# A change to a kernel

A Trainium2 kernel in raw Bass. Each change is traced through the code before it is run; then its result is given, and at the end why.

## The inputs

From the reference program:

~~~python
kernel_name = 'mk_gnn_preln_d4_gnn_r8_6a350a'
~~~

The reference program's inputs, by name, type and shape:

~~~text
x: float32 [6250, 128]
src: int32 [100000]
dst: int32 [100000]
L0_gnn_W1: float32 [3, 128, 128]
L0_gnn_b1: float32 [3, 128]
L0_gnn_W2: float32 [3, 128, 128]
L0_gnn_b2: float32 [3, 128]
L0_gnn_g: float32 [3, 2, 128]
L0_gnn_be: float32 [3, 2, 128]
L0_gnn_rm: float32 [3, 2, 128]
L0_gnn_rv: float32 [3, 2, 128]
L1_gnn_W_msg: float32 [128, 128]
L1_gnn_b_msg: float32 [128]
L1_gnn_W_att: float32 [256, 1]
L1_gnn_b_att: float32 [1]
L1_gnn_W_ih: float32 [384, 128]
L1_gnn_b_ih: float32 [384]
L1_gnn_W_hh: float32 [384, 128]
L1_gnn_b_hh: float32 [384]
L1_gnn_gamma: float32 [128]
L1_gnn_beta: float32 [128]
L2_gnn_enc_w1: float32 [128, 128]
L2_gnn_enc_b1: float32 [128]
L2_gnn_enc_w2: float32 [128, 128]
L2_gnn_enc_b2: float32 [128]
L2_gnn_conv_w: float32 [5, 128, 128]
L2_gnn_gru_wih: float32 [384, 128]
L2_gnn_gru_whh: float32 [384, 128]
L2_gnn_gru_bih: float32 [384]
L2_gnn_gru_bhh: float32 [384]
L2_gnn_dec_w1: float32 [128, 128]
L2_gnn_dec_b1: float32 [128]
L2_gnn_dec_w2: float32 [128, 128]
L2_gnn_dec_b2: float32 [128]
L3_gnn_W: float32 [128, 128]
L3_gnn_b: float32 [128]
~~~

## The kernel

This version passes the check below. Parts that the changes do not touch are left out, as marked.

~~~python
from collections import defaultdict
from contextlib import ExitStack, contextmanager
from dataclasses import dataclass
import numpy as np
import concourse.bass as bass
from concourse import mybir
F32 = mybir.dt.float32
BF16 = mybir.dt.bfloat16
U8 = mybir.dt.uint8
U16 = mybir.dt.uint16
I16 = mybir.dt.int16
F16 = mybir.dt.float16
# ... lines 13 to 19 left out
D = 128
P = 128
NB = -(-N // P)
NP = NB * P
# ... lines 24 to 28 left out
SLOTS = 7
# ... lines 30 to 32 left out
PARTS = [(0, 4), (4, 3)]
PAIR = 2 * P
NCHUNK = (NB + 1) // 2
# ... lines 36 to 38 left out
HALF_BYTES = 13 * PAIR
# ... lines 40 to 44 left out
MOST_BANKS = 7
# ... lines 46 to 54 left out
WIDE_SLOTS = 3
CUT_SLOTS = 3
HEAD = 6
TAKE_AT = 1
# ... lines 59 to 64 stand in the diff
    return half * HALF_COLS[0] - LEAD[half]
KEY_BASE = 0x20000000
PAD_KEY = 0x28000000
MAGIC = float(3 << 22)
EDGE_P, EDGE_L = 125, 800
LOG_FREE = 10
# ... lines 71 to 74 left out
TILE = 256
# ... lines 76 to 109 left out
def scratch(nc, ctx, name, shape, dt=F32):
    return ctx.enter_context(nc.sbuf_tensor(f"{name}_{nc.next_id()}", shape, dt))
class Count:
    def __init__(self, engine, sem):
        self.engine, self.sem, self.n = engine, sem, 0
    def up(self):
        self.n += 1
        return 1
class Sorter:
    def __init__(self, ch):
        self.ch, self.e = ch, ch.engine
# ... lines 121 to 124 left out
    def stage(self, source, target, bit, c0=0, c1=FREE):
# ... lines 126 to 128 left out
    def turn(self, source, target, bit, c0=0, c1=FREE, falls=True):
# ... lines 130 to 132 left out
        for n in range(2 if falls else 1):
            (a, b), (lo, hi) = runs(source, n), runs(target, n)
            turned, kept = (b, a) if n == 0 else (a, b)
# ... lines 136 to 139 left out
def sort_edges(nc, net, src, dst, many, hot, loads):
    ps = net.ps
    matrices, vectors, directs, x = loads
# ... lines 143 to 147 left out
    with ExitStack() as tmp, stage(nc, *names) as (block, s):
        def sb(name, shape, dt=F32):
            return scratch(nc, tmp, name, shape, dt)
# ... lines 151 to 156 left out
        A = [sb(f"lines{b}", [P, FREE]) for b in (0, 1)]
        B = [sb(f"columns{b}", [P, FREE]) for b in (0, 1)]
# ... lines 159 to 186 left out
        def _(e):
# ... lines 188 to 221 left out
            at = 0
# ... lines 223 to 425 left out
    ps = net.ps
# ... lines 427 to 481 left out
    ps = net.ps
# ... lines 483 to 486 left out
        def sb(name, shape, dt):
            return scratch(nc, ctx, name, shape, dt)
# ... lines 489 to 674 left out
        def sb(name, shape, dt):
            return scratch(nc, ctx, name, shape, dt)
# ... lines 677 to 688 left out
class Net:
    def __init__(self, nc, ctx):
        self.nc, self.ctx = nc, ctx
        sb = self.sb
        self.hT = sb("hT", [P, NP])
        self.xN = sb("xN", [P, NP])
        self.ident = sb("ident", [P, P])
        self.zero = sb("zero", [P, 512], BF16)
        self.eps = sb("eps", [P, 1])
        self.root_power = sb("root_power", [P, 2])
        self.ps = ctx.enter_context(nc.psum_tensor("ps", [P, 8, 512], F32))
    def use_counts(self, ctx, count, more):
        self.count, self.more = count, more
        self.aggT = scratch(self.nc, ctx, "aggT", [P, NP])
        self.hN = scratch(self.nc, ctx, "hN", [P, 2 * NP])
        self.ring = scratch(self.nc, ctx, "ring", [P, SLOTS, HALF_BYTES], U8)
    def sb(self, name, shape, dt=F32):
        return self.ctx.enter_context(self.nc.sbuf_tensor(name, shape, dt))
# ... lines 707 to 720 left out
    def rsqrt(ch, y, var, root, t):
        e = ch.engine
        e.reciprocal(y, root).then_inc(ch.sem, ch.up()); e.wait_ge(ch.sem, ch.n)
        e.tensor_tensor(t, y, y, ALU.mult).then_inc(ch.sem, ch.up()); e.wait_ge(ch.sem, ch.n)
        e.scalar_tensor_tensor(t, var, LN_EPS, t, ALU.add, ALU.mult).then_inc(ch.sem, ch.up()); e.wait_ge(ch.sem, ch.n)
        e.tensor_scalar(t, t, -0.5, 1.5, ALU.mult, ALU.add).then_inc(ch.sem, ch.up()); e.wait_ge(ch.sem, ch.n)
        e.tensor_tensor(y, y, t, ALU.mult).then_inc(ch.sem, ch.up()); e.wait_ge(ch.sem, ch.n)
    def norm(self, add, before=None):
        nc, ps = self.nc, self.ps
# ... lines 730 to 793 left out
                e.sem_inc(s["stats"])
# ... lines 795 to 834 left out
        nc, ps = self.nc, self.ps
# ... lines 836 to 883 left out
        table, row = self.count_rows(plane)
# ... lines 885 to 901 left out
        nc, ps = self.nc, self.ps
        turns = NB // SLOTS
        first = plane == 0
# ... lines 905 to 921 left out
            def run(e, body, begin=lambda half: None, end=lambda half: None):
                begin(0)
                loops = turns - 1 if first else turns
                with e.Fori(0, loops) as kk:
                    body(kk, kk, first, 0)
                if first:
                    body(turns - 1, turns - 1, False, 0)
                end(0)
                begin(1)
                with e.Fori(0, turns) as kk:
                    body(kk + turns, kk, False, 1)
                end(1)
# ... lines 934 to 1093 left out
    def dense(self, source, layers, target, first_relu=False):
        nc, ps = self.nc, self.ps
        L = len(layers)
# ... lines 1097 to 1139 left out
        nc, ps = self.nc, self.ps
# ... lines 1141 to 1207 left out
        nc, ps = self.nc, self.ps
# ... lines 1209 to 1226 left out
    def attend(self, msg, scores, source_scores, gate_room, plane=0):
        nc, ps = self.nc, self.ps
# ... lines 1229 to 1233 left out
        with ExitStack() as tmp, stage(nc, *names, credited=credited) as (block, s):
# ... lines 1235 to 1251 left out
            def _(e):
                e.wait_ge(cleared, 1)
                for half in (0, 1):
                    with e.Fori(0, turns) as kk:
                        for j in range(SLOTS):
                            n = kk * SLOTS + (half * NB + j)
                            for c, (w0, size) in enumerate(MM_CHUNKS[half]):
# ... lines 1259 to 1261 left out
                                e.activation(gate[:, w0:w0 + size], scores[:, o:o + size], ACT.Sigmoid,
                                             bias=source_scores[:, bass.ds(kk * SLOTS + j, 1)])\
# ... lines 1264 to 1317 left out
    def batch_norm(self, gamma, beta):
# ... lines 1319 to 1323 left out
        with ExitStack() as tmp, stage(nc, "passed", "dve", "stats", "root", "inv", "done") as (block, s):
            def sb(n, shape):
                return scratch(nc, tmp, n, shape)
            stats, mv = sb("bn_st", [P, parts, 6]), sb("bn_mv", [P, 2])
            root, inv, t, scale, shift = (sb(f"bn_{n}", [P, 1]) for n in ("root", "inv", "t", "scale", "shift"))
# ... lines 1329 to 1337 left out
                e.sem_inc(s["stats"])
# ... lines 1339 to 1343 left out
                e.sem_inc(s["inv"])
            @block.scalar
            def _(e):
# ... lines 1347 to 1349 left out
                with e.Fori(0, NSLAB) as i:
                    e.activation(self.hT[:, bass.ds(i * SLAB, SLAB)], self.hT[:, bass.ds(i * SLAB, SLAB)], ACT.Identity,
                                 scale=scale[:, 0:1], bias=shift[:, 0:1]).then_inc(s["done"], 1)
                e.wait_ge(s["done"], NSLAB)
    def finish(self, out):
        nc, ps = self.nc, self.ps
        with ExitStack() as tmp, stage(nc, "passed", "store", *pairs("cut"), credited=pairs("turned", "added")) as (block, s):
            part = self.pieces(tmp)
            def cols(i, u):
# ... lines 1359 to 1417 left out
@dataclass(frozen=True)
class Enter:
    gru: object
    gamma: object
# ... lines 1422 to 1427 stand in the diff
@dataclass(frozen=True)
class Chunk:
    first: int
    blocks: int
# ... lines 1432 to 1441 left out
    def cols(self):
        return slice(self.first * P, (self.first + self.blocks) * P)
    @property
    def size(self):
        return self.blocks * P
class Flow:
# ... lines 1448 to 1454 stand in the diff
        self.need = [[0] * NB for _ in layers]
        made = 0
        ahead = HEAD if enter is None else HEAD + ENTER["source"]
        for q in range(3):
            for b, n in self.chunk_blocks(q):
                made += 1
                at = b - ahead - (enter is not None and b == 0)
                self.head.append(Chunk(b, n, -1, -1, at, -made, 0, 0, at + ahead - HEAD, made, 0))
        if enter is not None:
            ahead += 2 * len(self.head) + LAG + WIDE_SLOTS
            for j, c in enumerate(self.head):
                self.chunks.append(Chunk(c.first, c.blocks, -2, -1, 2 * j - ahead, j + 1, j % 2, int(j > 0), 0, 0, 0))
        self.before = len(self.chunks)
        for n in range(len(layers)):
            for q in range(3):
# ... lines 1470 to 1476 stand in the diff
                                             at + LAG, made, late))
        self.starting, self.turning = defaultdict(list), defaultdict(list)
        for c in self.chunks:
            self.starting[c.at].append(c)
        for c in self.head + self.chunks[self.before:]:
            if c.layer + 1 < len(layers):
                if c.layer < 0 or self.kinds[c.layer] != "decode":
                    self.turning[c.product].append(c)
                    self.products = c.made
# ... lines 1486 to 1494 stand in the diff
        return self.enter.gru if c.layer < 0 else self.layers[c.layer]
    def gated_due(self, g):
        return [c for c in self.starting[g] if c.layer < 0 or self.kinds[c.layer] in ("gru", "decode")]
# ... lines 1498 to 1507 left out
    def taken(self, third, upto):
        done = [sum(len(self.takes(t)[i]) for t in range(third)) for i in (0, 1)]
        return [done[i] + sum(c < upto for c in self.takes(third)[i]) for i in (0, 1)]
    def run(self):
        net, nc, ps = self.net, self.net.nc, self.net.ps
# ... lines 1513 to 1518 stand in the diff
            "high", "hi", "lo", "wide_act", "wide_dve", "used", "summed", "took_dve", "took_act", "product", "kept",
# ... lines 1520 to 1534 stand in the diff
                bn_stats = net.hN[:, NP:NP + 6 * NB].rearrange("p (k n) -> p k n", n=6)
                inv, off, root = ([scratch(nc, tmp, f"{m}{u}", [P, 2]) for u in (0, 1)] for m in ("inv", "off", "root"))
            rows = net.ring[:, :, :].rearrange("p j f -> p (j f)")[:, 0:ROW_SLOTS * ROW_BYTES].rearrange("p (j f) -> p j f", f=ROW_BYTES)
            def source(layer, k, n=1):
# ... lines 1539 to 1544 left out
            def along(row, n):
                return row.rearrange("p (a f) -> p a f", a=1).to_broadcast([P, n, P])
# ... lines 1547 to 1551 left out
            def _(e):
# ... lines 1553 to 1555 left out
                def store(e, q):
                    blocks = self.chunk_blocks(q)
                    groups = [blocks[i:i + 1] for i in range(len(blocks))] if q == 2 else [blocks]
                    at = sum(len(self.chunk_blocks(j)) for j in range(q))
# ... lines 1560 to 1587 left out
            def _(e):
                ch = Count(e, s["pool"])
                def inverse_root(y, t, m, var):
                    e.tensor_scalar(t, var, LN_EPS, None, ALU.add).then_inc(ch.sem, ch.up()); e.wait_ge(ch.sem, ch.n)
                    e.tensor_tensor(y, t, net.root_power[:, 0:y.shape[1]], ALU.pow).then_inc(ch.sem, ch.up()); e.wait_ge(ch.sem, ch.n)
                    e.tensor_tensor(t, y, y, ALU.mult).then_inc(ch.sem, ch.up())
# ... lines 1594 to 1600 stand in the diff
                        e.tensor_tensor(bn[:, 2:3], bn[:, 2:3], bn[:, 3:4], ALU.mult).then_inc(ch.sem, ch.up()); e.wait_ge(ch.sem, ch.n)
                        e.tensor_tensor(bn[:, 5:6], bn[:, 2:3], self.enter.gamma, ALU.mult).then_inc(ch.sem, ch.up()); e.wait_ge(ch.sem, ch.n)
                        e.tensor_tensor(bn[:, 6:7], bn[:, 0:1], bn[:, 5:6], ALU.mult).then_inc(ch.sem, ch.up()); e.wait_ge(ch.sem, ch.n)
                        e.tensor_tensor(bn[:, 7:8], self.enter.beta, bn[:, 6:7], ALU.subtract).then_inc(s["factors"], 1)
                    for c in self.entering_at(g - ENTER["root"]):
                        u = c.made % 2
                        y, t, m = inv[u][:, 0:c.blocks], root[u][:, 0:c.blocks], off[u][:, 0:c.blocks]
                        e.wait_ge(s["seen"], 2 * c.made - 1)
                        if c.made > 2:
# ... lines 1610 to 1616 stand in the diff
                    if g >= CUT_SLOTS:
                        e.wait_ge(s["used"], g - CUT_SLOTS + 1)
                    e.tensor_tensor(lo[:, g % CUT_SLOTS, :], source(n, k), high[:, g % CUT_SLOTS, :].bitcast(F32), ALU.subtract)\
                        .then_inc(s["lo"], 1)
                    for c in self.due(g - CHAIN["scaled"], "decode"):
# ... lines 1622 to 1628 stand in the diff
                        e.tensor_tensor(y, y, t, ALU.mult).then_inc(ch.sem, ch.up()); e.wait_ge(ch.sem, ch.n)
                        e.tensor_tensor(m, mean, y, ALU.mult).then_inc(ch.sem, ch.up()); e.wait_ge(ch.sem, ch.n)
                        e.tensor_scalar(m, m, -1.0, None, ALU.mult).then_inc(s["scaled"], 1)
                    for c in self.due(g - CHAIN["bias"], "decode"):
                        e.wait_ge(s["kept"], c.made)
# ... lines 1634 to 1636 left out
            def _(e):
                for g in self.steps:
                    if 0 <= g < total:
# ... lines 1640 to 1643 left out
                        early = True
                        for c, (w0, size) in enumerate(SUMS[q]):
                            if early and w0 + size > BY_ACT[q]:
                                e.wait_ge(s["wide_dve"], g + 1)
                                early = False
# ... lines 1649 to 1680 left out
                    for c in self.entering_at(g - ENTER["coded"]):
# ... lines 1682 to 1684 left out
                        if c.made > 2:
                            e.wait_ge(s["entered"], c.made - 2)
                        e.matmul(ps[:, 6, 0:c.size], self.enter.dense[0][0], room[2][c.made % 2][:, 0:c.size], start=True, stop=True)\
                            .then_inc(s["coded"], 1)
                    for c in self.entering_at(g - ENTER["encoded"]):
                        e.wait_ge(s["code"], min(c.made + 1, len(self.head)))
                        if c.made > 1:
# ... lines 1692 to 1698 stand in the diff
                            if act:
                                e.wait_ge(s["took_act"], act)
                        bank = 0 if c.lane else 5
                        if c.layer >= 0 and self.kinds[c.layer] == "out":
                            if c.late > 1 + c.apart:
                                e.wait_ge(s["done"], c.late - 1 - c.apart)
# ... lines 1705 to 1710 left out
                        elif gated:
                            gru = self.step(c)
# ... lines 1713 to 1721 left out
                                .then_inc(s["gates"], 1)
                        else:
                            if c.turn > 1 + c.apart:
                                e.wait_ge(s["mid" if L > 1 else "next"], c.turn - 1 - c.apart)
# ... lines 1726 to 1731 stand in the diff
                        e.matmul(ps[:, 1 if c.lane else 6, 0:c.size], layers[c.layer][1][0], room[0][c.turn % 2][:, 0:c.size],
                                 start=True, stop=True).then_inc(s["second"], 1)
                    for c in self.due(g - CHAIN["hidden"], "decode"):
                        e.wait_ge(s["next"], c.turn)
                        e.wait_ge(s["kept"], self.products)
# ... lines 1737 to 1778 left out
            def _(e):
                for g in self.steps:
                    if 0 <= g < total:
# ... lines 1782 to 1786 left out
                        e.wait_ge(s[f"row{g % ROW_SLOTS}"], g // ROW_SLOTS * 16 + 16)
                        if g >= WIDE_SLOTS:
                            e.wait_ge(s["used"], g - WIDE_SLOTS + 1)
                        widen(e.copy, g, 0, BY_ACT[q]).then_inc(s["wide_act"], 1)
                    if g >= NB and g % NB == TAKE_AT and g // NB <= last_third:
                        take(e, g // NB - 1, self.takes(g // NB - 1)[1], "took_act")
# ... lines 1793 to 1799 stand in the diff
                            if c.turn > 2:
                                e.wait_ge(s["next"], c.turn - 2)
                            for i in (0, 1):
                                e.activation(room[i][u][:, 0:c.size], ps[:, bank, i * PAIR:i * PAIR + c.size], ACT.Sigmoid,
                                             bias=self.step(c).b_sum[i]).then_inc(s["rz"], 1)
                        else:
                            _, func, scale, bias = layers[c.layer][0]
                            e.wait_ge(s["first"], c.turn)
                            if L > 1 and c.turn > 2:
                                e.wait_ge(s["second"], c.turn - 2)
                            out = room[0][u][:, 0:c.size] if L > 1 else net.hT[:, c.cols]
                            e.activation(out, ps[:, bank, 0:c.size], func, scale=scale, bias=bias)\
# ... lines 1812 to 1818 stand in the diff
                            e.activation(room[2][u][:, 0:c.size], room[2][u][:, 0:c.size], ACT.Tanh, bias=self.step(c).b_in[2])\
                                .then_inc(s["new"], 1)
                        elif L > 1:
                            _, func, scale, bias = layers[c.layer][1]
                            e.wait_ge(s["second"], c.turn)
                            e.activation(net.hT[:, c.cols], ps[:, 1 if c.lane else 6, 0:c.size], func, scale=scale, bias=bias)\
                                .then_inc(s["next"], 1)
                    for c in self.entering_at(g - ENTER["normal"]):
# ... lines 1827 to 1829 left out
                        e.activation(room[0][c.made % 2][:, 0:c.size], net.hT[:, c.cols], ACT.Identity, scale=bn[:, 5:6],
                                     bias=bn[:, 7:8]).then_inc(s["normal"], 1)
# ... lines 1832 to 1836 left out
                    for c in self.entering_at(g - ENTER["code"]):
                        _, func, _, bias = self.enter.dense[0]
                        e.wait_ge(s["coded"], c.made)
                        if c.made > 2:
                            e.wait_ge(s["encoded"], c.made - 2)
                        e.activation(mid[c.made % 2][:, 0:c.size], ps[:, 6, 0:c.size], func, bias=bias).then_inc(s["code"], 1)
                    for c in self.entering_at(g - ENTER["entered"]):
# ... lines 1844 to 1849 stand in the diff
                            e.wait_ge(s["opened"], c.late - 2)
                        e.activation(mid[c.late % 2][:, 0:c.size], ps[:, SOURCE, 0:c.size], ACT.Relu,
                                     bias=layers[c.layer].after.first[1]).then_inc(s["relu"], 1)
                    for c in self.due(g - CHAIN["opened"], "decode"):
                        e.wait_ge(s["biased"], c.late)
                        e.activation(mid[c.late % 2][:, 0:c.size], mid[c.late % 2][:, 0:c.size], ACT.Sigmoid).then_inc(s["opened"], 1)
                    for c in self.due(g - CHAIN["kept"], "decode"):
                        u = c.late % 2
                        e.wait_ge(s["scaled"], c.late)
                        for b in range(c.blocks):
                            ins = e.activation(source(c.layer + 1, c.first + b), net.xN[:, (c.first + b) * P:(c.first + b + 1) * P],
                                               ACT.Relu, scale=inv[u][:, b:b + 1], bias=off[u][:, b:b + 1])
                        ins.then_inc(s["kept"], 1)
                    for c in self.turning[behind]:
                        if c.layer < 0 and self.enter is not None:
# ... lines 1865 to 1871 stand in the diff
                ch = Count(e, s["dve"])
                for g in self.steps:
                    if 0 <= g < total:
# ... lines 1875 to 1904 left out
                                e.tensor_tensor(h, h, new, ALU.add).then_inc(s["next"], 1)
# ... lines 1906 to 1913 left out
                                e.tensor_tensor(h, h, new, ALU.add).then_inc(s["next"], 1)
                            else:
                                e.tensor_tensor(h, h, new, ALU.add).then_inc(ch.sem, ch.up()); e.wait_ge(ch.sem, ch.n)
                                e.tensor_scalar(h, h, 0.0, None, ALU.max).then_inc(s["next"], 1)
# ... lines 1918 to 1939 left out
                            e.tensor_copy(source(0, c.first, c.blocks), ps[:, SOURCE, 0:c.size]).then_inc(s["kept"], 1)
# ... lines 1941 to 1945 left out
                    for c in self.due(g - CHAIN["scaled"], "decode"):
# ... lines 1947 to 1955 left out
                        for b in range(c.blocks):
                            e.bn_aggr(mv[u][:, b, :], stats[u][:, b, :]).then_inc(s["spread"], 1)
                    for c in self.due(g - WIDE_SLOTS, "out"):
                        x = net.xN[:, c.cols]
# ... lines 1960 to 1965 stand in the diff
                    e.wait_ge(s["done"], self.chunks[-1].late)
def program(nc, a, out):
    count = nc.dram_tensor("count", [NP, ROW], U8, kind="Internal").ap()
    more = nc.dram_tensor("more", [(PLANES - 1) * NP, ROW], U8, kind="Internal").ap()
    with ExitStack() as ctx:
        net = Net(nc, ctx)
        sb = net.sb
# ... lines 1973 to 1975 left out
        names, matrices = {}, []
        for key, blocks in (("1ih", gates(a["L1_gnn_W_ih"])), ("1hh", gates(a["L1_gnn_W_hh"])),
                            ("2e1", [a["L2_gnn_enc_w1"]]), ("2e2", [a["L2_gnn_enc_w2"]]),
                            ("2ih", gates(a["L2_gnn_gru_wih"])), ("2hh", gates(a["L2_gnn_gru_whh"])),
                            ("2d1", [a["L2_gnn_dec_w1"]]), ("2d2", [a["L2_gnn_dec_w2"]]), ("3", [a["L3_gnn_W"]])):
            names[key] = range(len(matrices), len(matrices) + len(blocks))
            matrices += blocks
        def column(v):
# ... lines 1984 to 1990 left out
        b_att = sb("b_att", [P, 1])
        b_msg = sb("b_msg", [P, D])
        w_msg = sb("w_msg", [P, D + 1])
        att_rep = sb("att_rep", [P, P])
# ... lines 1995 to 2003 left out
        directs = [(b_msg[:, :], a["L1_gnn_b_msg"].rearrange("(a f) -> a f", a=1).to_broadcast([P, D])),
                   (w_msg[:, 0:D], a["L1_gnn_W_msg"])]
        layers0, steps = 3, 5
        w12 = sb("w12", [P, layers0, 2, D])
# ... lines 2008 to 2013 stand in the diff
            vectors += [(by_layer(vec[:, 0, :])[:, :, n], v.rearrange("l f -> f l"))]
        for q, v in enumerate((a["L0_gnn_g"], a["L0_gnn_be"], a["L0_gnn_rm"], a["L0_gnn_rv"])):
# ... lines 2016 to 2025 stand in the diff
            e.tensor_tensor(bn[:, 1, :], bn[:, 1, :], vec[:, 1, :], ALU.mult).then_inc(ch.sem, ch.up()); e.wait_ge(ch.sem, ch.n)
            e.tensor_tensor(bn[:, 3, :], vec[:, 0, :], vec[:, 3, :], ALU.subtract).then_inc(ch.sem, ch.up()); e.wait_ge(ch.sem, ch.n)
            e.tensor_tensor(bn[:, 3, :], bn[:, 3, :], bn[:, 1, :], ALU.mult).then_inc(ch.sem, ch.up()); e.wait_ge(ch.sem, ch.n)
# ... lines 2029 to 2035 stand in the diff
                def _(e):
                    e.tensor_tensor(b1s[:, :], b1i[:, :], b1h[:, :], ALU.add).then_inc(s["one"], 1)
                    e.tensor_tensor(b2s[:, :], b2i[:, :], b2h[:, :], ALU.add).then_inc(s["one"], 1)
# ... lines 2039 to 2051 stand in the diff
        encoder = [(wt("2e1")[0], ACT.Relu, 1.0, e1[:, :]), (wt("2e2")[0], ACT.Identity, 1.0, e2[:, :])]
        def gated_layer():
            scores = net.hN[:, 0:NP]
            gate_room = net.hN[:, NP:NP + HALF_BYTES]
            net.norm(add=True)
            with nc.sbuf_tensor(f"msg_{nc.next_id()}", [P, NP], F32) as msg:
                net.messages(msg, w_msg[:, :], b_msg[:, :], b_att[:, 0:1], source_scores)
                net.target_scores(att_rep[:, :], scores)
                net.attend(msg, scores, source_scores, gate_room)
                if net.many_planes:
                    net.other_planes(lambda plane: net.attend(msg, scores, source_scores, gate_room, plane))
        def encode():
            net.gru(wt("1ih"), wt("1hh"), *gru_biases(b1i, b1h, b1s))
            net.batch_norm(gam[:, :], bet[:, :])
            net.norm(add=True)
            net.dense(net.hT, encoder, net.hT)
        def decode():
            net.dense(net.hT, [(wt("2d1")[0], ACT.Relu, 1.0, d1[:, :]), (wt("2d2")[0], ACT.Sigmoid, 1.0, d2[:, :])], net.hT,
# ... lines 2070 to 2081 stand in the diff
                 weights=[w_steps[:, n, :] for n in range(steps)],
                 enter=Enter(Gru(wt("1ih"), wt("1hh"), *gru_biases(b1i, b1h, b1s)), gam[:, :], bet[:, :], encoder)).run()
        flag = nc.values_load(many[0:1, 0:1], min_val=0, max_val=1)
        with nc.If(flag > 0):
# ... lines 2086 to 2116 left out
~~~

## The check

Each version is built for the chip and then run in the instruction-level simulator with its race detector on. The run must end, and the outputs must be finite and agree with the reference within bounds. A version can fail by a data race, a semaphore race, a deadlock, NaN or inf, wrong values, a read of memory that it has not written, or a refusal by the build. The simulator fills memory that was never written with NaN and refuses most reads of bytes that still belong to an earlier tile.

## Change 1, to the kernel above

~~~diff
--- before.py
+++ after.py
@@ -59,6 +59,8 @@
 LAG = 4
 CHAIN = {"hidden": 5, "decoded": 7, "relu": 8, "biased": 10, "opened": 11, "scaled": 12, "kept": 14, "bias": 17}
 STORE_AT = 15
+LEAVE = {"first": 0, "relu": 3, "second": 4, "shift": 7, "seen": 7, "root": 8, "even": 11, "turned": 12, "state": 15, "message": 16, "score": 18,
+         "sent": 19, "scored": 21}
 ENTER = {"normal": 0, "turned": 0, "added": 2, "root": 3, "even": 5, "back": 5, "plain": 7, "coded": 7, "code": 9, "encoded": 10, "entered": 12, "source": 12}
 EVERY = 4
 def first_column(half):
@@ -1422,6 +1424,15 @@
     beta: object
     dense: list
 @dataclass(frozen=True)
+class Leave:
+    first: tuple
+    second: tuple
+    message: tuple
+    target: object
+    target_scores: object
+    source_scores: object
+    messages: object
+@dataclass(frozen=True)
 class Out:
     weight: object
     out: object
@@ -1448,7 +1459,7 @@
     def __init__(self, net, layers, weights=None, add_self=False, enter=None):
         self.net, self.layers, self.weights, self.add_self, self.enter = net, layers, weights, add_self, enter
         self.gated = isinstance(layers[0], Gru)
-        self.kinds = ["dense" if isinstance(l, list) else "out" if isinstance(l, Out) else "decode" if l.after else "gru"
+        self.kinds = ["dense" if isinstance(l, list) else "leave" if isinstance(l, Leave) else "out" if isinstance(l, Out) else "decode" if l.after else "gru"
                       for l in layers]
         self.total = 3 * len(layers) * NB
         self.head, self.chunks = [], []
@@ -1470,7 +1481,8 @@
                 third = 3 * n + q
                 base, tail = (third + 1) * NB, third + 1 == 3 * len(layers)
                 for j, (b, nb) in enumerate(self.chunk_blocks(q)):
-                    at = base + (TAKE_AT + 1 + 2 * j if tail else 1 + EVERY * j)
+                    spaced = 2 if tail and self.kinds[n] != "leave" else EVERY
+                    at = base + (TAKE_AT + 1 if tail else 1) + spaced * j
                     made += n + 1 < len(layers)
                     late = 1 + sum(c.layer == n for c in self.chunks)
                     self.chunks.append(Chunk(b, nb, n, third, at, len(self.chunks) + 1, j % 2 if tail else 0, int(tail and j > 0),
@@ -1486,9 +1498,11 @@
                 for b in range(c.first, c.first + c.blocks):
                     self.need[c.layer + 1][b] = c.made
         self.entering = {c.at: c for c in self.head} if enter is not None else {}
-        self.steps = range(-ahead, self.chunks[-1].at + LAG + WIDE_SLOTS + 1)
+        self.steps = range(-ahead, self.chunks[-1].at + (LEAVE["scored"] if self.kinds[-1] == "leave" else LAG + WIDE_SLOTS) + 1)
     def due(self, g, kind):
         return [c for c in self.starting[g] if c.layer >= 0 and self.kinds[c.layer] == kind]
+    def blocks_upto(self, c):
+        return sum(d.blocks for d in self.chunks if d.layer == c.layer and d.late <= c.late)
     def entering_at(self, g):
         return [self.entering[g]] if g in self.entering else []
     def step(self, c):
@@ -1513,6 +1527,8 @@
         total, gated, layers, add_self = self.total, self.gated, self.layers, self.add_self
         L = 0 if gated else len(layers[0])
         final = layers[-1].out if self.kinds[-1] == "out" else None
+        leaving = self.kinds[-1] == "leave"
+        dense = sum(self.kinds[c.layer] == "dense" for c in self.chunks)
         last_third = 3 * len(layers)
         SOURCE = 7
         names = [f"row{j}" for j in range(ROW_SLOTS)] + [
@@ -1520,15 +1536,16 @@
             "first", "second", "mid", "gates", "rz", "pre", "new", "next", "dve",
             "hidden", "relu", "decoded", "biased", "opened", "spread", "pool", "scaled", "biases", "last", "done", "store",
             "measured", "power", "factors", "normal", "turned", "added", "seen", "rooted", "even", "back", "plain",
-            "coded", "code", "encoded", "entered"]
+            "coded", "code", "encoded", "entered", *[f"lv_{n}" for n in LEAVE if leaving]]
         with ExitStack() as tmp, stage(nc, *names) as (block, s):
             wide = scratch(nc, tmp, "wide", [P, WIDE_SLOTS, ROW_BYTES], F32R)
             high = scratch(nc, tmp, "high", [P, CUT_SLOTS, P], I32)
             hi = scratch(nc, tmp, "hi", [P, CUT_SLOTS, P], F32R)
             lo = scratch(nc, tmp, "lo", [P, CUT_SLOTS, P], F32R)
-            room = [[scratch(nc, tmp, f"room{i}{u}", [P, PAIR]) for u in (0, 1)] for i in range(3 if gated else 1)]
+            room = [[scratch(nc, tmp, f"room{i}{u}", [P, PAIR]) for u in (0, 1)] for i in range(3 if gated or leaving else 1)]
             if final is not None:
                 mid = [scratch(nc, tmp, f"mid{u}", [P, PAIR]) for u in (0, 1)]
+            if final is not None or leaving:
                 stats = [scratch(nc, tmp, f"stats{u}", [P, 2, 6]) for u in (0, 1)]
                 mv = [scratch(nc, tmp, f"mv{u}", [P, 2, 2]) for u in (0, 1)]
                 bn = scratch(nc, tmp, "bn", [P, 8])
@@ -1594,7 +1611,7 @@
                     e.tensor_scalar(m, var, LN_EPS, -0.5, ALU.add, ALU.mult).then_inc(ch.sem, ch.up()); e.wait_ge(ch.sem, ch.n)
                     e.tensor_tensor(t, t, m, ALU.mult).then_inc(ch.sem, ch.up()); e.wait_ge(ch.sem, ch.n)
                     e.tensor_scalar(t, t, 1.5, None, ALU.add).then_inc(ch.sem, ch.up()); e.wait_ge(ch.sem, ch.n)
-                for g in range(self.steps[0], total):
+                for g in self.steps:
                     if self.enter is not None and g == self.head[0].at - 1:
                         e.wait_ge(s["measured"], 1)
                         inverse_root(bn[:, 2:3], bn[:, 3:4], bn[:, 4:5], bn[:, 1:2])
@@ -1610,7 +1627,17 @@
                             e.wait_ge(s["even"], c.made - 2)
                         inverse_root(y, t, m, mv[u][:, 0:c.blocks, 1])
                         e.tensor_tensor(y, y, t, ALU.mult).then_inc(s["rooted"], 1)
-                    if g < 0:
+                    for c in self.due(g - LEAVE["root"], "leave"):
+                        u = c.late % 2
+                        y, t, m = inv[u][:, 0:c.blocks], root[u][:, 0:c.blocks], off[u][:, 0:c.blocks]
+                        e.wait_ge(s["lv_seen"], self.blocks_upto(c))
+                        if c.late > 2:
+                            e.wait_ge(s["lv_even"], c.late - 2)
+                        inverse_root(y, t, m, mv[u][:, 0:c.blocks, 1])
+                        e.tensor_tensor(y, y, t, ALU.mult).then_inc(ch.sem, ch.up()); e.wait_ge(ch.sem, ch.n)
+                        e.tensor_tensor(m, mv[u][:, 0:c.blocks, 0], y, ALU.mult).then_inc(ch.sem, ch.up()); e.wait_ge(ch.sem, ch.n)
+                        e.tensor_scalar(m, m, -1.0, None, ALU.mult).then_inc(s["lv_root"], 1)
+                    if not 0 <= g < total:
                         continue
                     n, q, k = self.where(g)
                     e.wait_ge(s["high"], g + 1)
@@ -1622,7 +1649,7 @@
                         u = c.late % 2
                         mean, var = (mv[u][:, 0:c.blocks, i] for i in (0, 1))
                         y, t, m = inv[u][:, 0:c.blocks], root[u][:, 0:c.blocks], off[u][:, 0:c.blocks]
-                        e.wait_ge(s["spread"], sum(d.blocks for d in self.chunks if d.layer == c.layer and d.late <= c.late))
+                        e.wait_ge(s["spread"], self.blocks_upto(c))
                         if c.late > 2:
                             e.wait_ge(s["kept"], c.made - 2)
                         inverse_root(y, t, m, var)
@@ -1692,7 +1719,54 @@
                             e.wait_ge(s["entered"], c.made - 1)
                         e.matmul(ps[:, 6, PAIR:PAIR + c.size], self.enter.dense[1][0], mid[c.made % 2][:, 0:c.size], start=True, stop=True)\
                             .then_inc(s["encoded"], 1)
+                    for c in self.due(g - LEAVE["first"], "leave"):
+                        dve, _ = self.taken(c.third, MOST_BANKS)
+                        e.wait_ge(s["took_dve"], dve)
+                        if c.late > 1:
+                            e.wait_ge(s["lv_relu"], c.late - 1)
+                        if c.late > 3:
+                            e.wait_ge(s["lv_scored"], c.late - 3)
+                        e.matmul(ps[:, 4, 0:c.size], layers[c.layer].first[0], net.aggT[:, c.cols], start=True, stop=True)\
+                            .then_inc(s["lv_first"], 1)
+                    for c in self.due(g - LEAVE["second"], "leave"):
+                        e.wait_ge(s["lv_relu"], c.late)
+                        if c.late > 1:
+                            e.wait_ge(s["lv_shift"], c.late - 1)
+                        else:
+                            e.wait_ge(s["mid"], dense)
+                        for b in range(c.blocks):
+                            ins = e.matmul(ps[:, 5, b * P:(b + 1) * P], room[0][c.late % 2][:, b * P:(b + 1) * P],
+                                           layers[c.layer].second[0], start=True, stop=True)
+                        ins.then_inc(s["lv_second"], 1)
+                    for c in self.due(g - LEAVE["turned"], "leave"):
+                        e.wait_ge(s["lv_even"], c.late)
+                        if c.late > 1:
+                            e.wait_ge(s["lv_state"], c.late - 1)
+                        else:
+                            e.wait_ge(s["next"], dense)
+                        for b in range(c.blocks):
+                            ins = e.transpose(ps[:, 6, b * P:(b + 1) * P], room[2][c.late % 2][:, b * P:(b + 1) * P], net.ident[:, :])
+                        ins.then_inc(s["lv_turned"], 1)
+                    for c in self.due(g - LEAVE["message"], "leave"):
+                        e.wait_ge(s["lv_state"], c.late)
+                        if c.late > 1:
+                            e.wait_ge(s["lv_sent"], c.late - 1)
+                        else:
+                            e.wait_ge(s["kept"], self.products)
+                        for b in range(c.blocks):
+                            ins = e.matmul(ps[:, 7, b * (D + 1):(b + 1) * (D + 1)], net.hT[:, (c.first + b) * P:(c.first + b + 1) * P],
+                                           layers[c.layer].message[0], start=True, stop=True)
+                        ins.then_inc(s["lv_message"], 1)
+                    for c in self.due(g - LEAVE["score"], "leave"):
+                        e.wait_ge(s["lv_state"], c.late)
+                        e.wait_ge(s["lv_relu"], min(c.late + 4, self.chunks[-1].late))
+                        if c.late > 1:
+                            e.wait_ge(s["lv_scored"], c.late - 1)
+                        e.matmul(ps[:, 4, 0:c.size], layers[c.layer].target, net.hT[:, c.cols], start=True, stop=True)\
+                            .then_inc(s["lv_score"], 1)
                     for c in self.starting[g]:
+                        if c.layer >= 0 and self.kinds[c.layer] == "leave":
+                            continue
                         if c.third >= 0:
                             dve, act = self.taken(c.third, MOST_BANKS)
                             e.wait_ge(s["took_dve"], dve)
@@ -1726,6 +1800,8 @@
                             e.matmul(ps[:, bank, 0:c.size], layers[c.layer][0][0], net.aggT[:, c.cols], start=True, stop=True)\
                                 .then_inc(s["first"], 1)
                     for c in self.starting[g - 1] if L > 1 else ():
+                        if self.kinds[c.layer] == "leave":
+                            continue
                         e.wait_ge(s["mid"], c.turn)
                         if c.turn > 1 + c.apart:
                             e.wait_ge(s["next"], c.turn - 1 - c.apart)
@@ -1793,7 +1869,7 @@
                     behind = g - WIDE_SLOTS
                     for c in self.starting[behind]:
                         bank, u = 0 if c.lane else 5, c.turn % 2
-                        if c.layer >= 0 and self.kinds[c.layer] == "out":
+                        if c.layer >= 0 and self.kinds[c.layer] in ("out", "leave"):
                             continue
                         if gated:
                             e.wait_ge(s["gates"], c.turn)
@@ -1812,7 +1888,7 @@
                                 .then_inc(s["mid" if L > 1 else "next"], 1)
                     for c in self.starting[behind - 1]:
                         u = c.turn % 2
-                        if c.layer >= 0 and self.kinds[c.layer] == "out":
+                        if c.layer >= 0 and self.kinds[c.layer] in ("out", "leave"):
                             continue
                         if gated:
                             e.wait_ge(s["pre"], c.turn)
@@ -1844,6 +1920,30 @@
                         _, func, _, bias = self.enter.dense[1]
                         e.wait_ge(s["encoded"], c.made)
                         e.activation(net.hT[:, c.cols], ps[:, 6, PAIR:PAIR + c.size], func, bias=bias).then_inc(s["entered"], 1)
+                    for c in self.due(g - LEAVE["relu"], "leave"):
+                        _, func, scale, bias = layers[c.layer].first
+                        e.wait_ge(s["lv_first"], c.late)
+                        if c.late > 2:
+                            e.wait_ge(s["lv_second"], c.late - 2)
+                        else:
+                            e.wait_ge(s["second"], dense)
+                        e.activation(room[0][c.late % 2][:, 0:c.size], ps[:, 4, 0:c.size], func, scale=scale, bias=bias)\
+                            .then_inc(s["lv_relu"], 1)
+                    for c in self.due(g - LEAVE["even"], "leave"):
+                        u = c.late % 2
+                        e.wait_ge(s["lv_root"], c.late)
+                        if c.late > 2:
+                            e.wait_ge(s["lv_turned"], c.late - 2)
+                        for b in range(c.blocks):
+                            ins = e.activation(room[2][u][:, b * P:(b + 1) * P], net.xN[:, (c.first + b) * P:(c.first + b + 1) * P],
+                                               ACT.Relu, scale=inv[u][:, b:b + 1], bias=off[u][:, b:b + 1])
+                        ins.then_inc(s["lv_even"], 1)
+                    for c in self.due(g - LEAVE["state"], "leave"):
+                        e.wait_ge(s["lv_turned"], c.late)
+                        e.copy(net.hT[:, c.cols], ps[:, 6, 0:c.size]).then_inc(s["lv_state"], 1)
+                    for c in self.due(g - LEAVE["scored"], "leave"):
+                        e.wait_ge(s["lv_score"], c.late)
+                        e.copy(layers[c.layer].target_scores[:, c.cols], ps[:, 4, 0:c.size]).then_inc(s["lv_scored"], 1)
                     for c in self.due(g - CHAIN["relu"], "decode"):
                         e.wait_ge(s["hidden"], c.late)
                         if c.late > 2:
@@ -1865,7 +1965,9 @@
                             continue
                         e.wait_ge(s["product"], c.made)
                         e.copy(source(c.layer + 1, c.first, c.blocks), ps[:, SOURCE, 0:c.size]).then_inc(s["kept"], 1)
-                if final is None:
+                if leaving:
+                    e.wait_ge(s["lv_scored"], self.chunks[-1].late)
+                elif final is None:
                     e.wait_ge(s["next"], self.chunks[-1].turn)
             @block.vector
             def _(e):
@@ -1960,6 +2062,33 @@
                         e.wait_ge(s["last"], c.late)
                         e.wait_ge(s["biases"], c.late)
                         e.tensor_tensor(x, ps[:, 0 if c.lane else 5, 0:c.size], x, ALU.add).then_inc(s["done"], 1)
+                    for c in self.due(g - LEAVE["shift"], "leave"):
+                        u = c.late % 2
+                        e.wait_ge(s["lv_second"], c.late)
+                        e.tensor_tensor(room[1][u][:, 0:c.size].rearrange("p (b f) -> p b f", f=P),
+                                        ps[:, 5, 0:c.size].rearrange("p (b f) -> p b f", f=P),
+                                        along(layers[c.layer].second[1], c.blocks), ALU.add).then_inc(s["lv_shift"], 1)
+                        e.wait_ge(s["lv_shift"], c.late)
+                        e.scalar_tensor_tensor(net.xN[:, c.cols], room[1][u][:, 0:c.size], 0.0, net.xN[:, c.cols], ALU.max, ALU.add)\
+                            .then_inc(ch.sem, ch.up())
+                        e.wait_ge(ch.sem, ch.n)
+                        for b in range(c.blocks):
+                            e.bn_stats(stats[u][:, b, :], net.xN[:, (c.first + b) * P:(c.first + b + 1) * P]).then_inc(ch.sem, ch.up())
+                        e.wait_ge(ch.sem, ch.n)
+                        if c.late > 2:
+                            e.wait_ge(s["lv_root"], c.late - 2)
+                        for b in range(c.blocks):
+                            e.bn_aggr(mv[u][:, b, :], stats[u][:, b, :]).then_inc(s["lv_seen"], 1)
+                    for c in self.due(g - LEAVE["sent"], "leave"):
+                        made = ps[:, 7, 0:c.blocks * (D + 1)].rearrange("p (b f) -> p b f", f=D + 1)
+                        _, row, column = layers[c.layer].message
+                        e.wait_ge(s["lv_message"], c.late)
+                        e.tensor_scalar(layers[c.layer].source_scores[:, c.first:c.first + c.blocks].rearrange("p (b a) -> p b a", a=1),
+                                        made[:, :, D:D + 1], column, None, ALU.add).then_inc(ch.sem, ch.up())
+                        e.tensor_tensor(layers[c.layer].messages[:, c.cols].rearrange("p (b f) -> p b f", f=P), made[:, :, 0:D],
+                                        along(row, c.blocks), ALU.add).then_inc(ch.sem, ch.up())
+                        e.wait_ge(ch.sem, ch.n)
+                        e.sem_inc(s["lv_sent"])
                 if gated and final is None:
                     e.wait_ge(s["next"], self.chunks[-1].turn)
                 if final is not None:
@@ -2008,6 +2137,7 @@
         vec = sb("vec", [P, 5, 2 * layers0])
         bn = sb("bn", [P, 4, 2 * layers0])
         w_steps = sb("w_steps", [P, steps, D])
+        d2_row, b3_row = sb("d2_row", [P, D]), sb("b3_row", [P, D])
         def by_layer(tile):
             return tile.rearrange("p (l n) -> p l n", n=2)
         for n, v in enumerate((a["L0_gnn_b1"], a["L0_gnn_b2"])):
@@ -2016,10 +2146,24 @@
             vectors += [(vec[:, 1 + q, :], v.rearrange("l n f -> f (l n)"))]
         for n, m in enumerate((a["L0_gnn_W1"], a["L0_gnn_W2"])):
             directs += [(w12[:, :, n, :], m.rearrange("l i o -> i l o"))]
-        d2_row, b3_row = sb("d2_row", [P, D]), sb("b3_row", [P, D])
         directs += [(row[:, :], a[name].rearrange("(a f) -> a f", a=1).to_broadcast([P, D]))
                     for row, name in ((d2_row, "L2_gnn_dec_b2"), (b3_row, "L3_gnn_b"))]
         directs += [(w_steps[:, :, :], a["L2_gnn_conv_w"].rearrange("l i o -> i l o"))]
+        last_shift = sb("last_shift", [P, D])
+        net.wT = sb("wT", [P, len(matrices), P])
+        early = ExitStack()
+        rows_bn = scratch(nc, early, "rows_bn", [P, 7, D])
+        for q, v in enumerate((a["L0_gnn_b2"][layers0 - 1, :], *[a[f"L0_gnn_{name}"][layers0 - 1, 1, :] for name in ("g", "be", "rm", "rv")])):
+            directs += [(rows_bn[:, q, :], v.rearrange("(a f) -> a f", a=1).to_broadcast([P, D]))]
+        def norm_rows(ch):
+            e = ch.engine
+            shift, gain, mean, var, scale, t = (rows_bn[:, n, :] for n in (0, 1, 3, 4, 5, 6))
+            net.rsqrt(ch, scale, var, t, t)
+            e.tensor_tensor(scale, scale, gain, ALU.mult).then_inc(ch.sem, ch.up()); e.wait_ge(ch.sem, ch.n)
+            e.tensor_tensor(shift, shift, mean, ALU.subtract).then_inc(ch.sem, ch.up())
+            e.tensor_tensor(w12[:, layers0 - 1, 1, :], w12[:, layers0 - 1, 1, :], scale, ALU.mult).then_inc(ch.sem, ch.up()); e.wait_ge(ch.sem, ch.n)
+            e.tensor_tensor(shift, shift, scale, ALU.mult).then_inc(ch.sem, ch.up()); e.wait_ge(ch.sem, ch.n)
+            e.tensor_tensor(last_shift[:, :], shift, rows_bn[:, 2, :], ALU.add).then_inc(ch.sem, ch.up()); e.wait_ge(ch.sem, ch.n)
         def norm_factors(ch, vec, bn):
             e = ch.engine
             net.rsqrt(ch, bn[:, 1, :], vec[:, 4, :], bn[:, 0, :], bn[:, 2, :])
@@ -2029,7 +2173,6 @@
             e.tensor_tensor(bn[:, 3, :], bn[:, 3, :], vec[:, 2, :], ALU.add).then_inc(ch.sem, ch.up()); e.wait_ge(ch.sem, ch.n)
         def wt(key):
             return [net.wT[:, i, :] for i in names[key]]
-        net.wT = sb("wT", [P, len(matrices), P])
         def before_counts(spread):
             with stage(nc, "one", "root", "dve") as (block, s):
                 @block.vector
@@ -2039,13 +2182,16 @@
                     e.tensor_copy(att_rep[:, :], w_att[:, 1:2].to_broadcast([P, P])).then_inc(s["one"], 1)
                     e.wait_ge(s["one"], 3)
                     ch = Count(e, s["dve"])
-                    e.wait_ge(s["root"], 1)
+                    e.wait_ge(s["root"], 2)
                     norm_factors(ch, vec, bn)
+                    norm_rows(ch)
                 @block.scalar
                 def _(e):
                     e.activation(bn[:, 0, :], vec[:, 4, :], ACT.Sqrt, bias=net.eps[:, 0:1]).then_inc(s["root"], 1)
+                    e.activation(rows_bn[:, 6, :], rows_bn[:, 4, :], ACT.Sqrt, bias=net.eps[:, 0:1]).then_inc(s["root"], 1)
             net.norm(add=False, before=spread)
         build_counts(nc, net, a["src"], a["dst"], count, many[:, :], (matrices, vectors, directs, a["x"]), before_counts)
+        early.close()
         source_scores = sb("source_scores", [P, NB])
         def gru_biases(b_in, b_state, b_sum):
             return [[b[:, g:g + 1] for g in range(3)] for b in (b_in, b_state, b_sum)]
@@ -2070,12 +2216,16 @@
                       first_relu=True)
             net.norm(add=True)
         def layer_scales(n):
-            return [(w12[:, n, m, :], ACT.Relu, bn[:, 1, 2 * n + m:2 * n + m + 1], bn[:, 3, 2 * n + m:2 * n + m + 1]) for m in (0, 1)]
+            return [(w12[:, n, m, :], ACT.Relu, 1.0 if (n, m) == (layers0 - 1, 1) else bn[:, 1, 2 * n + m:2 * n + m + 1],
+                     bn[:, 3, 2 * n + m:2 * n + m + 1]) for m in (0, 1)]
         with ExitStack() as room:
             net.use_counts(room, count, more)
             net.many_planes = False
-            Flow(net, [layer_scales(n) for n in range(layers0)], add_self=True).run()
-            gated_layer()
+            scores, messages = net.aggT, net.hN[:, NP:2 * NP]
+            leave = Leave(layer_scales(layers0 - 1)[0], (w12[:, layers0 - 1, 1, :], last_shift[:, :]), (w_msg[:, :], b_msg[:, :], b_att[:, 0:1]),
+                          att_rep[:, :], scores, source_scores, messages)
+            Flow(net, [layer_scales(n) for n in range(layers0 - 1)] + [leave], add_self=True).run()
+            net.attend(messages, scores, source_scores, net.hN[:, 0:HALF_BYTES])
             step, decoded = [Gru(wt("2ih"), wt("2hh"), *gru_biases(b2i, b2h, b2s), after=after)
                              for after in (None, Decode((wt("2d1")[0], d1[:, :]), (wt("2d2")[0], d2_row[:, :]), b3_row[:, :]))]
             Flow(net, [step] * (steps - 1) + [decoded, Out(wt("3")[0], out)],
~~~

### Trace

1. Hunks in order.
- A `LEAVE` table of step offsets: first 0, relu 3, second 4, shift 7, seen 7, root 8, even 11, turned 12, state 15, message 16, score 18, sent 19, scored 21.
- A `Leave` record and the kind "leave".
- Chunk spacing: `EVERY` = 4 for a leave layer, also in the tail. `steps` is longer, and `blocks_upto` is added.
- `lv_*` semaphores. `room` has three pairs when leaving, and stats/mv/bn are allocated too.
- Pool: the loop runs over all steps, with the root work for leave.
- PE: first (bank 4), second (bank 5), turned (bank 6), message (bank 7), score (bank 4). Leave is skipped in the old chain.
- ACT: relu, even, state into `hT`, scored into `target_scores` (which is `aggT`). The final wait changes.
- DVE: shift into `room[1]`, `xN`, stats; sent into `messages` and `source_scores`.
- program: `rows_bn` in `early`, `last_shift`, moved tiles, `norm_rows` scaling `w12` in place, and `attend` on `aggT` and `hN`.

2. `norm_rows` arithmetic. Rows 0 to 4 are b2, g, be, rm, rv, and row 6 gets sqrt(rv+eps) from ACT. `net.rsqrt(ch, scale, var, t, t)` reads root `t` in the reciprocal before `t` is overwritten by y*y, with a wait between. Then scale = rstd*g and shift = (b2 - rm)*scale + be, and the columns of W2 are scaled. `layer_scales` gives 1.0 for (2, 1), so the other branch stays consistent. The vector engine waits `root` >= 2, and both increments come from ACT. The values hold. Whether the direct loads of `w12` and `rows_bn` have landed by then depends on lines left out.

3. Space. `rows_bn` is 7*512 = 3584 bytes, freed by `early.close()`. `last_shift` adds 512 bytes for good. The leaving flow holds six room tiles but no `mid`, less than the gated flow that already fits, apart from the 512 bytes. The total of the sort stage cannot be formed from the printed lines.

4. Operands. The message matmul writes 2*129 = 258 fp32 columns, inside one bank. PE writes PSUM only, Pool touches only `mv`, `inv`, `off`, `root` in SBUF, and the DVE shift has one PSUM input. All of these are legal under the Trainium skill's page on PSUM.

5. Is bank 4 free of the running sums? The split of the blocks into thirds and the bank map (`SUMS`, `takes`) are left out. The first product waits only `took_dve`, dropping the `took_act` count that the old path tests. Whether ACT takes anything in this flow is also left out. This stays open.

6. Chunk numbering. `late = 1 + sum(c.layer == n for c in self.chunks)`, so the leave chunks are 1, 2, 3, ... across the layer. In its first third, with base B, chunk j sits at `B + 1 + 4*j`: chunks 1 to 5 start at B+1, B+5, B+9, B+13, B+17. The PE loop goes through g in order.

7. First trips on PE.
- g = B+1: first(1). No `lv_relu` or `lv_scored` wait.
- g = B+5: first(2) waits `lv_relu` >= 1, which ACT makes at its step B+4 from `lv_first` 1. Before it, second(1) was not yet met. It is in step B+5 also (offset 4), after first(2), and waits `lv_relu` 1 and `mid` >= dense. Fine.
- g = B+9: first(3) waits `lv_relu` >= 2, made at ACT step B+8. Its reuse of `room[0]` waits only `second` of the dense layers. Fine.
- g = B+13: first(4) waits `lv_relu` >= 3 (ACT step B+12, which waits `lv_second` >= 1, issued at PE step B+5). Fine. Then `if c.late > 3: e.wait_ge(s["lv_scored"], c.late - 3)`, so `lv_scored` >= 1.

8. Who raises `lv_scored` to 1? Only ACT, in `e.copy(layers[c.layer].target_scores...).then_inc(s["lv_scored"], 1)`, at step B+1+21 = B+22, after `e.wait_ge(s["lv_score"], c.late)`, so `lv_score` >= 1. Who raises that? Only the PE matmul under `self.due(g - LEAVE["score"], "leave")`, at PE step B+1+18 = B+19. PE stands at B+13, six steps before it. An engine's own instruction stream is sequential, and the wait holds everything behind it. The reorder that the Trainium skill's page on the tensor engine gives PE covers only weight loads, and matmuls start in program order. So score(1) cannot be issued.

9. Could a different spacing rescue this? score(1) additionally waits `e.wait_ge(s["lv_relu"], min(c.late + 4, self.chunks[-1].late))`, that is `lv_relu` >= 5 with many chunks. `lv_relu` 5 needs `lv_first` 5, which PE issues after first(4), and first(4) needs scored(1), which needs score(1). The cycle is first(4) -> scored(1) -> score(1) -> relu(5) -> first(5) -> first(4). It closes whatever the offsets are. Even if only four chunks existed, the minimum would be 4, and relu(4) needs first(4). The distance 3 in one wait and 4 in the other contradict each other.

10. Does the layer have at least four chunks? `turns = NB // SLOTS` suggests that NB is a multiple of 7, and a chunk is at most two blocks (`PAIR` columns). `HALF_BYTES = 13 * PAIR` points to NB = 49, about 25 chunks. At least four certainly exist. The semaphore has no other increment and `stage` only creates it, so nothing pre-credits it: the `stage` call has no `credited` argument.

11. Remaining places, briefly.
- score(c) against later firsts on bank 4: their relus are waited, so this is the protection that makes the cycle.
- turned/state on bank 6 and message/sent on bank 7 wait the previous chunk. These close.
- `mv[u]` reuse: `lv_root` c-2 is waited before `bn_aggr`. This closes.
- Pool past `total`: `if not 0 <= g < total: continue` skips only the splitting work. No cycle there.
- `scores` in `aggT` during `attend`: its output and the offset `o` are left out.

12. Weighing. The open points (bank 4, direct loads, `aggT` in `attend`, the sort stage's space) rest on unseen lines. The cycle of steps 8 and 9 is certain on every schedule and is met in the first third of the leave layer, before `attend`. The forecast is that PE stops at first(4) waiting for `lv_scored` >= 1, the other engines run dry behind it, and the run ends as a deadlock.

Verdict before the run: it deadlocks (chance of passing: 3 in 100).

### Result

The version deadlocked.

~~~text
DeadlockException: Deadlock detected!
simulate(): machine quiescent with 13 timeline(s) still parked — deadlock:
  Core 0: PE waits for ACT, ACT waits for PE.
  The program has branches, so an instruction said to be still to come may never run.
  Core 0: PE is stuck at I-12404 (Matmult, kernel.py:1729): lv_scored_4105 (Sem168) is 0 and must be >= 1. ACT I-16509 (TensorCopy, kernel.py:1946) would add 1, but comes 35 instructions after I-16456, where ACT is stuck; 24 more instructions would add to it.
  Core 0: ACT is stuck at I-16456 (EventSemaphore, just before kernel.py:1930): lv_first_4093 (Sem156) is 3 and must be >= 4. PE I-12404 (Matmult, kernel.py:1729) would add 1, but PE is stuck at it; 21 more instructions would add to it.
  Core 0: PL is stuck at I-6551 (EventSemaphore, just before kernel.py:1608): lv_seen_4097 (Sem160) is 3 and must be >= 5. DVE I-19592 (BNStatsAggregate, kernel.py:2081) would add 1, but comes 5 instructions after I-19584, where DVE is stuck; 45 more instructions would add to it.
~~~

## Trying a fix

Steps 8 and 9 found it: PE I-12404 is first(4), holding `lv_scored` 0 against 1 while ACT holds `lv_first` 3 against 4. Both bank 4 waits must count what PE issued earlier; `c.late + 4` also overshoots at each third's end, where later chunks start late.

~~~diff
--- before.py
+++ after.py
@@ -1725,6 +1725,7 @@
                         if c.late > 1:
                             e.wait_ge(s["lv_relu"], c.late - 1)
-                        if c.late > 3:
-                            e.wait_ge(s["lv_scored"], c.late - 3)
+                        scored = sum(d.layer == c.layer and d.at + LEAVE["score"] < g for d in self.chunks)
+                        if scored:
+                            e.wait_ge(s["lv_scored"], scored)
                         e.matmul(ps[:, 4, 0:c.size], layers[c.layer].first[0], net.aggT[:, c.cols], start=True, stop=True)\
                             .then_inc(s["lv_first"], 1)
@@ -1760,5 +1761,5 @@
                     for c in self.due(g - LEAVE["score"], "leave"):
                         e.wait_ge(s["lv_state"], c.late)
-                        e.wait_ge(s["lv_relu"], min(c.late + 4, self.chunks[-1].late))
+                        e.wait_ge(s["lv_relu"], sum(d.layer == c.layer and d.at + LEAVE["first"] <= g for d in self.chunks))
                         if c.late > 1:
                             e.wait_ge(s["lv_scored"], c.late - 1)
~~~

Each wait now names only work that PE issued earlier. At B+19, score(1) waits five relus; at B+21, first(6) waits `lv_scored` 1. Bank 4 stays guarded in both directions, also across thirds. The dropped `took_act` wait, the left-out map of the sums and `aggT` in `attend` were hidden behind the deadlock and could still fail. The closed cycle outweighs them. Chance of passing: 77 in 100.

The patched version passed the check.

The run confirms that the build and simulator accept both counts together; neither was tested alone, and no chip ran the patched version. It cures the fault: bank 4 stays ordered and nothing of the change is given up. One correction: "at each third's end" is false for the last third, where `min(c.late + 4, self.chunks[-1].late)` caps the count. For the others the split is left out, so that overshoot is likely.

## Why change 1 failed

The Trainium skill's page on the tensor engine decides the case: matmuls start in program order, and only weight loads are pulled ahead. A wait on PE must therefore not depend on a matmul behind it. Before the change `gated_layer()` ran messages and target scores in separate calls after the flow, so no target score was issued between the first products of that flow. A chip would hang too (not run).

The trace in hindsight. The forecast was right, by the right cause. Steps 8 and 9 decided it.

Step 7 is false where it says of first(3) "Its reuse of `room[0]` waits only `second` of the dense layers": the relu of chunk 3 takes `if c.late > 2: e.wait_ge(s["lv_second"], c.late - 2)`, so `lv_second` >= 1. This does not touch the verdict. Step 11 is too narrow where it says that `if not 0 <= g < total: continue` skips only the splitting work: Pool's `scaled` and `bias` loops for "decode" stand behind it too. The flow with the leave layer has no decode chunks, so this is harmless here. Step 4 lists too little where it says that Pool touches only `mv`, `inv`, `off` and `root`: `inverse_root` also reads `net.root_power`. That tile is in SBUF too, so the operands stay legal.

Step 10 inferred 49 blocks and about 25 chunks from constants. The message confirms both: `lv_seen` 3+1+45 = 49, `lv_scored` 0+1+24 = 25.

The doubts of steps 2, 3, 5 and 11 rested on left-out lines. The build reached the simulator, which settles the space, and the patched version passed with the `took_dve` wait and the `attend` call unchanged.

To carry over. When a software pipeline shares a buffer, such as one PSUM bank, between two stages of one engine, compare every wait distance with the stage offset divided by the chunk spacing, in that engine's issue order. Do so again at the end of a group, where the spacing changes.
